# A change to a kernel

A Trainium2 kernel in raw Bass. Each change is traced through the code before it is run; then its result is given, and at the end why.

## The kernel

This version passes the check below. Parts that the changes do not touch are left out, as marked.

~~~python
from contextlib import ExitStack
import concourse.bass as bass
from concourse import mybir
ALU = mybir.AluOpType
ACT = mybir.ActivationFunctionType
AX = mybir.AxisListType.X
F32 = mybir.dt.float32
F32R = mybir.dt.float32r
BF16 = mybir.dt.bfloat16
U32 = mybir.dt.uint32
P = 128
HALF = 512
# ... lines 13 to 18 left out
def counted(value):
    return not isinstance(value, int) or value > 0
def flamingo_gated_layer(nc, x, ctx, mask, g_xattn, g_ffn, Wq, bq, Wk, bk, Wv, bv, W2, scale, scale1, out):
    B, C, T = x.shape
    S = ctx.shape[2]
    HEADS, D = 16, C // 16
    CB = C // P
    QH = P // D
    QUADS = C // P
    NQ = B * QUADS
    SJ = S // P
    TH = T // HALF
    TC = HALF // P
    KC = T // P
# ... lines 33 to 39 left out
    inv_scr = nc.dram_tensor("inv_scr", [TH, QH, HALF], F32, kind="Internal").ap()
    qx_scr = nc.dram_tensor("qx_scr", [2, B, T], F32, kind="Internal").ap()
    kx_scr = nc.dram_tensor("kx_scr", [4, B, S], F32, kind="Internal").ap()
    ctxs = ExitStack()
    with ctxs:
        def sem(name, stack=ctxs):
            return stack.enter_context(nc.semaphore(name))
        def sb(name, shape, dt, stack=ctxs):
            return stack.enter_context(nc.sbuf_tensor(name, shape, dt))
# ... lines 49 to 51 left out
        ones = sb("ones", [P, D], F32)
        neg_half = sb("neg_half", [P, CB], F32)
# ... lines 54 to 96 left out
        ve2 = sb("ve2", [P, 1], F32)
        rs2 = sb("rs2", [P, 1], F32)
# ... lines 99 to 134 left out
        v_masked = sem("v_masked")
        v_stored = [sem(f"v_stored{i}") for i in range(STG)]
        qk_hi = sem("qk_hi")
# ... lines 138 to 144 stand in the diff
        negmax_done = sem("negmax_done")
        max_turned = sem("max_turned")
        max_copied = sem("max_copied")
# ... lines 148 to 154 stand in the diff
        den_copied = sem("den_copied")
# ... lines 156 to 164 stand in the diff
        ffn_done = sem("ffn_done")
        ffn_added = sem("ffn_added")
        out_stored = sem("out_stored")
        last_done = sem("last_done")
# ... lines 169 to 171 left out
        with ExitStack() as st:
            w_names = ("k", "v", "q")
            c_raw = sb("c_raw", [P, CB, S], F32, st)
# ... lines 175 to 179 left out
            with ExitStack() as su:
# ... lines 181 to 186 left out
                kc = sb("kc", [B, 2, 64], F32R, su)
                gl = sb("gl", [P, 4], F32, su)
                gt = sb("gt", [P, 4], F32, su)
            W2B = KC // B
# ... lines 191 to 194 left out
            w2big = sb("w2big", [P, T], F32, st)
            w2nan = sb("w2nan", [P, T], BF16, st)
        with ExitStack() as at:
# ... lines 198 to 203 stand in the diff
            for i in range(2):
# ... lines 205 to 211 stand in the diff
            res = [sb(f"res{i}", [P, T], F32, at) for i in range(2)]
            y = sb("y", [P, T], F32, at)
            big = sb("big", [P, T], F32, at)
            y8 = sb("y8", [P, T], BF16, at)
            isnan = sb("isnan", [P, T], BF16, at)
            y8_t = sb("y8_t", [P, KC, P], BF16, at)
            v_t = [sb(f"v_t{i}", [P, SJ, P], F32, at) for i in range(2)]
            s_bank, o_bank, d_bank, x_bank = bank[0:3], bank[3], bank[4], bank[5:8]
# ... lines 220 to 224 left out
            def slots_of_group(g):
                first = XLEAD + 4 * (g - G_MAX)
                return range(first, min(first + 4, NSLOT)) if g >= G_MAX else range(0)
# ... lines 228 to 233 left out
            def run_batches(eng, batch):
                batch(0, True)
                if B > 2:
# ... lines 237 to 243 stand in the diff
            def loads_of_parity(m, p):
                return 8 * (m - p) + 16
            def maxima_at(n, k):
# ... lines 247 to 253 stand in the diff
                if k in F_JOBS:
                    JOBS.append((F_JOBS[k], k))
            JOB_AT = {job: at_ for at_, job in enumerate(JOBS)}
            def x_bank_of(n, kind, k):
                return x_bank[(len(JOBS) * n + JOB_AT[kind, k]) % NB3]
            def quad_of_job(n, kind, k):
                if kind == "tile":
                    return maxima_at(n, k)[0]
                return {"ffn0": n - 2, "ffn1": n - 2, "max1": n, "max0": n + 1}[kind]
            def freed(n, kind, k):
                place, back = JOB_AT[kind, k], 0
                while True:
                    place -= NB3
                    if place < 0:
                        place, back = place + len(JOBS), back + 1
                    if back > 3:
                        return None, 0
                    was, slot = JOBS[place]
                    m = quad_of_job(n - back, was, slot)
                    if not real(m):
                        continue
                    if was == "tile":
                        return max_done, 2 * NSLOT * m + 2 * (maxima_at(0, slot)[2] + 1)
                    if was in ("ffn0", "ffn1"):
                        return ffn_added, 2 * m + (was == "ffn1") + 1
                    return max_copied, 2 * m + (was == "max1") + 1
# ... lines 280 to 286 stand in the diff
                for n in range(NQ + 2):
                    period(n, n % 2)
            with nc.Block() as block:
                @block.gpsimd
                def _(pool):
                    def invert_std(b):
                        pool.wait_ge(ve_done, b + 1)
                        nc.gpsimd.tensor_tensor(rstd[:, :], ve[:, :], neg_half[:, :], ALU.pow).then_inc(rstd_done, 1)
                    def batch(b, more):
                        for e in range(2 * GK):
                            if e == GK and more:
                                invert_std(b + 1)
                            pool.wait_ge(qk_hi, b * 2 * GK + e + 1)
                            if counted(32 * (b * (2 * GK // STG) + e // STG)):
                                pool.wait_ge(qk_stored[e % STG], 32 * (b * (2 * GK // STG) + e // STG))
# ... lines 302 to 339 stand in the diff
                                       base=0, pattern=[[-1, P]], channel_multiplier=1).then_inc(ident_done, 1)
                    pool.memset(ones[:, :], 1.0).then_inc(ident_done, 1)
                    pool.memset(neg_half[:, :], -0.5).then_inc(ident_done, 1)
# ... lines 343 to 348 left out
                def _(sp):
                    def load_mask(b):
                        sp.dma_start(m_b[:, :], mask[b, 0, :].partition_broadcast(P)).then_inc(m_loaded, 16)
                    def batch(b, more):
                        if not more:
                            sp.wait_ge(clo_done, B * CB)
                            stack_k(0, 0)
# ... lines 356 to 362 stand in the diff
                            if not more and g == G - 4:
                                set_max(0, 0, 0)
# ... lines 365 to 371 stand in the diff
                            if GK <= g < GK + GV:
                                j = g - GK
                                sp.wait_ge(v_masked, b * GV + j + 1)
                                dst = v_scr[bass.ds(b * QUADS, QUADS), j * P:(j + 1) * P, :].rearrange("q s d -> s q d")
                                src = stage[:, g % STG].rearrange("p (q d) -> p q d", q=QUADS)
# ... lines 377 to 379 left out
                            s = slice((gg % 2) * HALF, (gg % 2 + 1) * HALF)
                            sp.wait_ge(qk_lo, b * 2 * GK + e + 1)
                            for part, src in ((0, stage_hi), (1, stage_lo)):
                                sp.dma_start(to[part, bass.ds(b * C + (gg // 2) * P, P), s],
                                             src[:, e % STG].bitcast(F32)).then_inc(qk_stored[e % STG], 16)
                    def wait_stored(b):
                        for i in range(STG):
# ... lines 387 to 410 stand in the diff
                        sp.dma_start(v_t[p][:, :, :], v_scr[bass.ds(m, 1), :, :].rearrange("o (j s) d -> s (o j) d", s=P)).then_inc(v_loaded[p], 16)
                    def move_den(m, th):
                        sp.wait_ge(den_copied, 2 * m + th + 1)
                        sp.dma_start(den_c[:, :], den[0:P:D, :]).then_inc(den_moved, 16)
                    def move_inv(m, th):
                        sp.wait_ge(inv_done, 2 * (2 * m + th + 1))
# ... lines 417 to 428 stand in the diff
                    def turn_y8(m):
                        sp.wait_ge(norm_done, NORM_STEPS * (m + 1))
                        if counted(m):
                            sp.wait_ge(ffn_done, 2 * m)
                        sp.dma_start_transpose(y8_t[:, :, :], y8[:, :]).then_inc(y8_turned, 16)
                    def set_max(m, th, p):
                        sp.wait_ge(max_copied, 2 * m + th + 1)
                        sp.dma_start(q_st[p][KX:KS, th, :, :].bitcast(F32), max_rows[:, :].bitcast(F32)).then_inc(max_set, 16)
                    def turn_last():
                        for h in range(2):
                            sp.wait_ge(last_done, 10 + F8_STEPS * (h + 1))
                            if h == 0:
                                sp.wait_ge(ffn_done, 2 * LAST)
                            sp.dma_start_transpose(y8_t[:, 4 * h:4 * h + 4, :], y8[:, h * HALF:(h + 1) * HALF]).then_inc(last_turned[h], 16)
                    def store_last(p):
                        for h in range(2):
                            s = slice(h * HALF, (h + 1) * HALF)
                            sp.wait_ge(ffn_added, 2 * LAST + h + 1)
                            sp.dma_start(out_rows[bass.ds(LAST * P, P), s], res[p][:, s]).then_inc(half_stored[h], 16)
                    def load_res(m, p):
                        if counted(16 * (m - 1)):
                            sp.wait_ge(out_stored, 16 * (m - 1))
                        sp.dma_start(res[p][:, :], x_rows[bass.ds(m * P, P), :]).then_inc(res_loaded[p], 16)
                    def store(m, p):
                        sp.wait_ge(ffn_added, 2 * (m + 1))
                        sp.dma_start(out_rows[bass.ds(m * P, P), :], res[p][:, :]).then_inc(out_stored, 16)
# ... lines 455 to 461 stand in the diff
                        if ordinary(n - 2):
                            turn_y8(n - 2)
                        if ordinary(n - 1):
                            move_inv(n - 1, 1)
                        if real(n):
                            set_max(n, 1, p)
                        if ordinary(n - 1):
                            spread_inv(n - 1, 1)
                        if real(n):
# ... lines 471 to 476 stand in the diff
                            store(n - 2, p)
                        if real(n):
                            move_inv(n, 0)
                        if real(n + 1):
                            set_max(n + 1, 0, 1 - p)
                        if real(n):
                            spread_inv(n, 0)
                        if n == LAST:
# ... lines 485 to 500 left out
                    sp.dma_start(qx_scr.rearrange("r b t -> b r t"), qx[:, :, :].bitcast(F32)).then_inc(stored, 16)
                    sp.dma_start(kx_scr[0], kx[:, :].bitcast(F32)).then_inc(stored, 16)
                    for r in range(1, 4):
                        sp.dma_start(kx_scr[r].rearrange("b (u v) -> b u v", v=64),
                                     kc[:, min(r, 2) - 1, :].bitcast(F32).unsqueeze(1).broadcast_to((B, S // 64, 64))).then_inc(stored, 16)
                    run_batches(sp, batch)
                    run_periods(period)
                    sp.wait_ge(out_stored, 16 * LAST)
# ... lines 509 to 511 left out
                def _(act):
# ... lines 513 to 573 left out
                                copy_max(-1, 0, 0, 55)
                    def exp(n, k):
                        c, h = k // QH, k % QH
# ... lines 577 to 593 stand in the diff
                    def copy_max(n, m, th, k):
                        act.wait_ge(max_turned, 2 * m + th + 1)
                        if counted(16 * (2 * m + th)):
                            act.wait_ge(max_set, 16 * (2 * m + th))
                        nc.scalar.activation(max_rows[:, :], x_bank_of(n, f"max{th}", k)[0:2 * QH * TC, 0:P],
                                             ACT.Copy).then_inc(max_copied, 1)
                    def scale_rstd(m):
                        act.wait_ge(rs2_done, m + 1)
                        nc.scalar.activation(rss[:, :], scl[:, :], ACT.Copy, scale=rs2[:, 0:1]).then_inc(norm_done, 1)
                        act.wait_ge(norm_done, NORM_STEPS * m + 7)
                        nc.scalar.activation(nb2[:, :], mv2[:, 0:1], ACT.Copy, scale=rss[:, 1:2]).then_inc(norm_done, 1)
                    def normalize_last(m, p):
                        act.wait_ge(rs2_done, m + 1)
                        nc.scalar.activation(rss[:, :], scl[:, :], ACT.Copy, scale=rs2[:, 0:1]).then_inc(last_normed, 1)
# ... lines 608 to 614 left out
                    def normalize(m, p):
                        act.wait_ge(norm_done, NORM_STEPS * m + 8)
                        nc.scalar.activation(y[:, :], res[p][:, :], ACT.Identity, bias=nb2[:, 0:1],
                                             scale=rss[:, 0:1]).then_inc(norm_done, 1)
# ... lines 619 to 651 left out
                def _(pe):
                    def turn_w(n):
                        pe.wait_ge(w_loaded[n], 16)
                        for cb in range(CB):
# ... lines 656 to 659 left out
                            for ob in range(CB):
                                last = nc.tensor.transpose(w_bank(n, cb)[:, ob * P:(ob + 1) * P],
# ... lines 662 to 676 left out
                    def batch(b, more):
                        for g in range(G):
# ... lines 679 to 685 left out
                            for cb in range(CB):
# ... lines 687 to 699 left out
                                for n, (a, m) in enumerate(pairs):
                                    last = nc.tensor.matmul(acc, a, m, start=(cb == 0 and n == 0),
                                                            stop=(cb == CB - 1 and n == 2))
                                if cb == CB - 1:
                                    last.then_inc(group_done, 1)
                                if not more and cb < len(slots_of_group(g)):
                                    slot(-1, 1, slots_of_group(g)[cb])
                    def scores(n, p, k):
                        th, j, h = k // 32, k % 32 // QH, k % QH
                        if j == 0 and h == 0:
                            pe.wait_ge(max_set, 16 * (2 * n + th + 1))
                        if counted(NSLOT * n + k - NB3 + 1):
                            pe.wait_ge(exp_done, NSLOT * n + k - NB3 + 1)
                        else:
                            pe.wait_ge(evacuated, (B - 1) * G + 4 * NB_LAST + k + 1)
                        nc.tensor.matmul(s_bank_of(n, k)[:, :], k_st[p][0:KS, h, j * P:(j + 1) * P],
                                         q_st[p][0:KS, th, h, :], start=True, stop=True).then_inc(scores_ready, 1)
                    def wait_bank(n, kind, k):
                        free, count = freed(n, kind, k)
                        if free is not None and counted(count):
# ... lines 720 to 727 stand in the diff
                        nc.tensor.matmul(x_bank_of(n, "tile", k)[:, :], q_st[p][0:KX, th, h, tc * P:(tc + 1) * P],
                                         k_st[p][0:KX, h, sh * HALF:(sh + 1) * HALF],
                                         start=True, stop=True).then_inc(x_ready, 1)
                    def times_v(m, p, c):
                        th, j = c // SJ, c % SJ
# ... lines 733 to 736 left out
                        if j == 0:
                            if counted(2 * m + th):
                                pe.wait_ge(o_copied, 2 * m + th)
                        pe.wait_ge(exp_done, NSLOT * m + QH * (c + 1))
                        for h in range(QH):
                            last = nc.tensor.matmul(o_bank[D * h:D * (h + 1), :], v_t[p][:, j, D * h:D * (h + 1)],
# ... lines 743 to 756 stand in the diff
                        for c in (2 * SJ - 2, 2 * SJ - 1):
                            for h in range(QH):
                                last = nc.tensor.matmul(d_bank[D * h:D * (h + 1), :], ones[:, :], probs[:, c % PR, h, :],
                                                        start=False, stop=(c == 2 * SJ - 1))
                        last.then_inc(den_done, 1)
                    def ffn_last(n):
                        for part in range(2):
                            pe.wait_ge(last_turned[part], 16)
                            for half, at_ in ((0, FFN_AT[0]), (1, FFN_AT[1])):
                                if part == 0:
                                    wait_bank(n, f"ffn{half}", at_)
                                for kc in range(4 * part, 4 * part + 4):
                                    last = nc.tensor.matmul(x_bank_of(n, f"ffn{half}", at_)[:, :], y8_t[:, kc, :],
                                                            w2q[:, kc, half * HALF:(half + 1) * HALF],
                                                            start=(kc == 0), stop=(kc == KC - 1))
                                if part == 1:
                                    last.then_inc(ffn_done, 1)
                    def turn_max(n, k, m, th):
                        pe.wait_ge(negmax_done, 3 * (2 * m + th + 1))
# ... lines 776 to 817 stand in the diff
                        if n - 2 == LAST:
                            ffn_last(n)
                    pe.wait_ge(ident_done, 4)
                    pe.wait_ge(ident_copied, 1)
                    pe.wait_ge(mask_loaded, 32)
                    nc.tensor.transpose(bank[3][:, 0:B * SJ], m_nat[:, :], ident_f[0:B * SJ, 0:B * SJ]).then_inc(m_turned, 1)
# ... lines 824 to 827 left out
                def _(dve):
# ... lines 829 to 833 left out
                    def evacuate(b, g, more):
# ... lines 835 to 841 left out
                        if GK <= g < GK + GV:
                            nc.vector.tensor_tensor(to, acc, bias_v[:, :], ALU.add).then_inc(evacuated, 1)
                        else:
                            bias, m, gg = (bias_k, m_b, g) if g < GK else (bias_q, m_bs, g - GK - GV)
                            s = slice((gg % 2) * HALF, (gg % 2 + 1) * HALF)
                            nc.vector.scalar_tensor_tensor(to, acc, bias[:, gg // 2:gg // 2 + 1], m[:, s],
                                                           ALU.add, ALU.mult).then_inc(evacuated, 1)
                    def round_w2(b):
                        dve.wait_ge(w2_loaded, 16 * (b + 1))
                        for a in range(W2B):
                            wf = w2f[:, a]
                            q = w2q[:, bass.ds(b * W2B + a, 1), :].rearrange("p a n -> p (a n)")
                            done = (b * W2B + a) * (F8_STEPS + 1)
                            nc.vector.tensor_scalar(wf, wf, scl1[:, 0:1], None, ALU.mult).then_inc(w2_chain, 1)
                            for step in range(F8_STEPS):
                                dve.wait_ge(w2_chain, done + step + 1)
                                f8_step(step, wf, w2big[:, :], q, w2nan[:, :]).then_inc(w2_chain, 1)
                            dve.wait_ge(w2_chain, done + F8_STEPS + 1)
# ... lines 860 to 958 left out
                    def maximum(n, m, i, k):
# ... lines 960 to 964 left out
                        at = h * TC + tc
                        nc.vector.tensor_reduce(part_max[:, th, sh, at:at + 1], x_bank_of(n, "tile", k)[:, :], AX,
                                                ALU.max).then_inc(max_done, 2)
                    def negate_max(m, th):
                        done = 3 * (2 * m + th)
                        dve.wait_ge(max_done, 2 * NSLOT * m + 2 * 32 * (th + 1))
                        dve.wait_ge(init_done, 1)
                        if counted(done):
                            dve.wait_ge(negmax_done, done)
                        nc.vector.tensor_tensor(row_max[:, :], part_max[:, th, 0], part_max[:, th, 1], ALU.max).then_inc(negmax_done, 1)
                        dve.wait_ge(negmax_done, done + 1)
# ... lines 976 to 978 left out
                        nc.vector.tensor_scalar(neg_max[:, 0:R], row_max[:, :], -1.0, None, ALU.mult).then_inc(negmax_done, 1)
                        dve.wait_ge(negmax_done, done + 2)
                        nc.vector.scalar_tensor_tensor(neg_max[:, R:2 * R], row_max[:, :], -1.0, neg_max[:, 0:R].bitcast(F32),
                                                       ALU.mult, ALU.subtract).then_inc(negmax_done, 1)
                    def invert(m, th):
                        done = 2 * (2 * m + th)
# ... lines 985 to 988 left out
                        dve.wait_ge(inv_done, done + 1)
                        dve.wait_ge(tm_loaded, 16 * TH * (m + 1))
                        nc.vector.scalar_tensor_tensor(inv_c[:, :], inv_c[:, :], g1[:, 0:1], tm_c[:, th], ALU.mult,
                                                       ALU.mult).then_inc(inv_done, 1)
                    def norm(m, p, step):
                        x1 = res[p]
                        dve.wait_ge(norm_done, NORM_STEPS * m + step)
# ... lines 996 to 999 left out
                        elif step == 5:
                            if counted(m):
                                dve.wait_ge(rs2_done, m)
                            ins = nc.vector.tensor_scalar(ve2[:, :], mv2[:, 1:2], EPS, None, ALU.add)
                        else:
                            if step == 12:
                                dve.wait_ge(y8_turned, 16 * m)
                            ins = f8_step(step - 9, y[:, :], big[:, :], y8[:, :], isnan[:, :])
                        ins.then_inc(norm_done, 1)
                    def add_ffn(n, m, p, half, k):
                        s = slice(half * HALF, (half + 1) * HALF)
                        dve.wait_ge(ffn_done, 2 * m + half + 1)
                        nc.vector.scalar_tensor_tensor(res[p][:, s], x_bank_of(n, f"ffn{half}", k)[:, :], g2[:, 0:1],
                                                       res[p][:, s], ALU.mult, ALU.add).then_inc(ffn_added, 1)
                    def finish_last(m, p):
                        x1 = res[p]
# ... lines 1016 to 1022 stand in the diff
                        nc.vector.tensor_tensor(x1[:, a], x1[:, a], y[:, a], ALU.add).then_inc(last_done, 1)
                        dve.wait_ge(last_done, 2)
                        nc.vector.bn_stats(st2[:, 0], x1[:, a]).then_inc(last_done, 1)
# ... lines 1026 to 1032 stand in the diff
                        dve.wait_ge(last_done, 6)
                        nc.vector.tensor_tensor(x1[:, b], x1[:, b], y[:, b], ALU.add).then_inc(last_done, 1)
                        dve.wait_ge(last_done, 7)
                        nc.vector.bn_stats(st2[:, 1], x1[:, b]).then_inc(last_done, 1)
                        dve.wait_ge(last_done, 8)
                        nc.vector.bn_aggr(mv2[:, :], st2[:, :, :]).then_inc(last_done, 1)
                        dve.wait_ge(last_done, 9)
                        dve.wait_ge(rs2_done, m)
                        nc.vector.tensor_scalar(ve2[:, :], mv2[:, 1:2], EPS, None, ALU.add).then_inc(last_done, 1)
                    def round_last(m):
                        for h in range(2):
                            s = slice(h * HALF, (h + 1) * HALF)
                            dve.wait_ge(last_normed, 3 + h)
                            for step in range(F8_STEPS):
                                dve.wait_ge(last_done, 10 + F8_STEPS * h + step)
                                if step == 3:
                                    dve.wait_ge(y8_turned, 16 * m)
                                f8_step(step, y[:, s], big[:, s], y8[:, s], isnan[:, s]).then_inc(last_done, 1)
                    NORM_AT = {43: (2, 3), 44: (4,), 45: (5,), 59: (9, 10)}
                    NORM_AT_2 = {3: (11,), 11: (12,), 19: (13, 14)}
                    def slot(n, p, k):
                        m, odd, i = maxima_at(n, k)
                        if real(m):
                            maximum(n, m, i, k)
                        if k == 19 and real(n):
# ... lines 1058 to 1067 stand in the diff
                            invert(n, 0)
                        if ordinary(n - 1):
                            for step in NORM_AT.get(k, ()):
                                norm(n - 1, 1 - p, step)
                        if ordinary(n - 2):
                            for step in NORM_AT_2.get(k, ()):
                                norm(n - 2, p, step)
                    def period(n, p):
                        for k in range(NSLOT):
# ... lines 1077 to 1104 left out
~~~

## The check

Each version is built for the chip and then run in the instruction-level simulator with its race detector on. The run must end, and the outputs must be finite and agree with the reference within bounds. A version can fail by a data race, a semaphore race, a deadlock, NaN or inf, wrong values, a read of memory that it has not written, or a refusal by the build. The simulator fills memory that was never written with NaN and refuses most reads of bytes that still belong to an earlier tile. The race detector takes semaphore waits and drains, with what follows from them, as order. Queue order serves between TensorE's matmuls and transposes, except in the row-tile case below; on another engine it does not order a compute instruction's write after an earlier compute instruction's read, whatever the distance. It also counts as data races, when nothing orders them, two engines on one PSUM bank and 32-partition quadrant, reads included; two matmuls from different row tiles of one tiling mode into one bank and quadrant; and two Pool instructions in which different Q7 cores both read or both write the same 16 partitions, the cores being counted from each operand's start partition. A wait on an engine's compute instruction covers its earlier compute instructions. Most reads of SBUF or PSUM bytes last written under another tensor's name are refused, padding included.

## Change 1, to the kernel above

~~~diff
--- before.py
+++ after.py
@@ -138,7 +138,8 @@
         qk_lo = sem("qk_lo")
         qk_stored = [sem(f"qk_stored{i}") for i in range(STG)]
         init_done = sem("init_done")
-        stacked = [sem(f"stacked{i}") for i in range(TH)]
+        k_stacked = sem("k_stacked")
+        q_stacked = [sem(f"q_stacked{i}") for i in range(TH)]
         v_loaded = [sem(f"v_loaded{i}") for i in range(2)]
         x_ready = sem("x_ready")
         max_done = sem("max_done")
@@ -148,7 +149,7 @@
         max_set = sem("max_set")
         scores_ready = sem("scores_ready")
         exp_done = sem("exp_done")
-        pair_done = sem("pair_done")
+        sum_done = sem("sum_done")
         pv_done = sem("pv_done")
         den_done = sem("den_done")
         o_copied = sem("o_copied")
@@ -156,9 +157,10 @@
         den_moved = sem("den_moved")
         inv_done = sem("inv_done")
         inv_moved = sem("inv_moved")
-        inv_spread = sem("inv_spread")
+        inv_spread = [sem(f"inv_spread{i}") for i in range(TH)]
         tm_loaded = sem("tm_loaded")
         res_loaded = [sem(f"res_loaded{i}") for i in range(2)]
+        half_weighed = sem("half_weighed")
         norm_done = sem("norm_done")
         rs2_done = sem("rs2_done")
         y8_turned = sem("y8_turned")
@@ -198,6 +200,20 @@
             NSLOT = 2 * SJ * QH
             KX, KS = 98, 100
             PR = 4
+            GROUPS = ((0, 1, 2), (3, 4, 5), (6, 7))
+            NG = TH * len(GROUPS)
+            ADDS_AT = {}
+            for gi, blocks in enumerate(GROUPS):
+                for place in range(1, len(blocks)):
+                    ADDS_AT[blocks[place]] = (gi, blocks[0] if place == 1 else None)
+            ADDED = {}
+            ADDS = 0
+            for j_ in range(SJ):
+                if j_ in ADDS_AT:
+                    ADDS += 2
+                    ADDED[j_] = ADDS
+                else:
+                    ADDED[j_] = ADDS + 2
             XLEAD = 19
             NB3 = 3
             k_st, q_st = [], []
@@ -205,7 +221,7 @@
                 k_st.append(sb(f"k_st{i}", [P, QH, S], F32R, at))
                 q_st.append(sb(f"q_st{i}", [P, TH, QH, HALF], F32R, at))
             probs = sb("probs", [P, PR, QH, HALF], F32, at)
-            pair_sum = sb("pair_sum", [P, 2, QH, HALF], F32, at)
+            group_sum = sb("group_sum", [P, 2, QH, HALF], F32, at)
             o_raw = sb("o_raw", [P, TH, HALF], F32, at)
             den = sb("den", [P, HALF], F32, at)
             inv_b = sb("inv_b", [P, TH, HALF], F32, at)
@@ -237,7 +253,7 @@
                     with eng.Fori(1, B - 1) as b:
                         batch(b, True)
                 batch(B - 1, False)
-            STACK_DMAS = (8, 4)
+            STACK_DMAS = 4
             NORM_STEPS = 15
             def real(n):
                 return not isinstance(n, int) or 0 <= n < NQ
@@ -247,7 +263,9 @@
                 return (n + 1, 1, k - XLEAD) if k >= XLEAD else (n, 0, k + NSLOT - XLEAD)
             def s_bank_of(n, k):
                 return s_bank[(NSLOT * n + k) % NB3]
-            F_JOBS = {23: "max1", 34: "ffn0", 50: "ffn1", 55: "max0"}
+            F_JOBS = {23: "max1", 31: "ffn0", 47: "ffn1", 55: "max0"}
+            DEN_AT = {19: 0, 35: 1, 43: 2, 59: 3}
+            DEN_AFTER = {3: 4, 11: 5}
             JOBS = []
             for k in range(NSLOT):
                 JOBS.append(("tile", k))
@@ -280,7 +298,7 @@
             def tile_of_max(i):
                 return i // 32, i % 32 // 8, i % 8 // 2, i % 2
             LAST = NQ - 1
-            FFN_AT = (34, 50)
+            FFN_AT = (31, 47)
             def ordinary(m):
                 return real(m) and m != LAST
             def run_periods(period):
@@ -302,38 +320,57 @@
                             g = e if e < GK else e + GV
                             nc.gpsimd.tensor_tensor(stage_lo[:, e % STG], stage[:, g % STG], stage_hi[:, e % STG].bitcast(F32),
                                                     ALU.subtract).then_inc(qk_lo, 1)
-                    def add_pair(n, r):
-                        a = 2 * r % PR
-                        if counted(SJ * n + r - 1):
-                            pool.wait_ge(den_done, SJ * n + r - 1)
-                        for h in range(QH):
-                            pool.wait_ge(exp_done, NSLOT * n + 2 * QH * r + QH + h + 1)
-                            nc.gpsimd.tensor_tensor(pair_sum[:, r % 2, h], probs[:, a, h], probs[:, a + 1, h],
-                                                    ALU.add).then_inc(pair_done, 1)
-                    def weigh(m):
-                        if counted(NORM_STEPS * m):
-                            pool.wait_ge(norm_done, NORM_STEPS * m)
-                        pool.wait_ge(o_copied, 2 * (m + 1))
-                        pool.wait_ge(inv_spread, 16 * 2 * (m + 1))
-                        nc.gpsimd.tensor_tensor(y[:, :], o_raw[:, :, :].rearrange("p a t -> p (a t)"),
-                                                inv_b[:, :, :].rearrange("p a t -> p (a t)"), ALU.mult).then_inc(norm_done, 1)
+                    def add_block(n, c, half):
+                        th, j = c // SJ, c % SJ
+                        gi, opening = ADDS_AT[j]
+                        r = th * len(GROUPS) + gi
+                        hs = slice(2 * half, 2 * half + 2)
+                        if opening is not None and half == 0 and counted(NG * n + r - 1):
+                            pool.wait_ge(den_done, NG * n + r - 1)
+                        pool.wait_ge(exp_done, NSLOT * n + QH * c + 2 * half + 2)
+                        if opening is None:
+                            pool.wait_ge(sum_done, ADDS * (TH * n + th) + ADDED[j] - 4 + half + 1)
+                            before = group_sum[:, r % 2, hs]
+                        else:
+                            before = probs[:, (th * SJ + opening) % PR, hs]
+                        nc.gpsimd.tensor_tensor(group_sum[:, r % 2, hs], before, probs[:, c % PR, hs],
+                                                ALU.add).then_inc(sum_done, 1)
+                    def weigh(m, th):
+                        pool.wait_ge(o_copied, 2 * m + th + 1)
+                        pool.wait_ge(inv_spread[th], 16 * (m + 1))
+                        if th == 0:
+                            if m > 0:
+                                pool.wait_ge(norm_done, NORM_STEPS * (m - 1) + 13)
+                            done = half_weighed
+                        else:
+                            if m > 0:
+                                pool.wait_ge(norm_done, NORM_STEPS * m)
+                            done = norm_done
+                        nc.gpsimd.tensor_tensor(y[:, th * HALF:(th + 1) * HALF], o_raw[:, th], inv_b[:, th],
+                                                ALU.mult).then_inc(done, 1)
                     def add_residual(m, p):
+                        pool.wait_ge(half_weighed, m + 1)
                         pool.wait_ge(norm_done, NORM_STEPS * m + 1)
                         pool.wait_ge(res_loaded[p], loads_of_parity(m, p))
                         nc.gpsimd.tensor_tensor(res[p][:, :], res[p][:, :], y[:, :], ALU.add).then_inc(norm_done, 1)
+                    def invert_std_2(m):
+                        if m == LAST:
+                            pool.wait_ge(last_done, 10)
+                        else:
+                            pool.wait_ge(norm_done, NORM_STEPS * m + 6)
+                        nc.gpsimd.tensor_tensor(rs2[:, :], ve2[:, :], neg_half[:, 0:1], ALU.pow).then_inc(rs2_done, 1)
                     def period(n, p):
-                        for r in range(SJ):
-                            if real(n) and (n, r) != (LAST, SJ - 1):
-                                add_pair(n, r)
-                            if r == 3 and ordinary(n - 1):
-                                weigh(n - 1)
+                        for c in range(2 * SJ):
+                            for half in range(2):
+                                if real(n) and c % SJ in ADDS_AT and (n, c) != (LAST, 2 * SJ - 1):
+                                    add_block(n, c, half)
+                                if (c, half) == (SJ + 2, 0) and real(n - 1):
+                                    invert_std_2(n - 1)
+                            if c == 2 and ordinary(n - 1):
+                                weigh(n - 1, 0)
+                            if c == SJ - 1 and ordinary(n - 1):
+                                weigh(n - 1, 1)
                                 add_residual(n - 1, 1 - p)
-                            if r == 4 and real(n - 1):
-                                if n - 1 == LAST:
-                                    pool.wait_ge(last_done, 10)
-                                else:
-                                    pool.wait_ge(norm_done, NORM_STEPS * (n - 1) + 6)
-                                nc.gpsimd.tensor_tensor(rs2[:, :], ve2[:, :], neg_half[:, 0:1], ALU.pow).then_inc(rs2_done, 1)
                     pool.memset(ident_f[:, :], 0.0).then_inc(ident_done, 1)
                     pool.wait_ge(ident_done, 1)
                     pool.affine_select(out=ident_f[:, :], in_=ident_f[:, :], compare_op=ALU.not_equal, fill=1.0,
@@ -356,7 +393,8 @@
                         for g in range(G):
                             if not more and g == 4:
                                 sp.wait_ge(xlo_done, B * CB)
-                                stack_q(0, 0)
+                                stack_q(0, 0, 0)
+                                stack_q(0, 1, 0)
                             if not more and g == GK + GV:
                                 sp.wait_ge(w2_done, B)
                                 load_v(0, 0)
@@ -365,7 +403,8 @@
                             if not more and g == G - 2:
                                 sp.wait_ge(group_done, B * G)
                                 stack_k(1, 1)
-                                stack_q(1, 1)
+                                stack_q(1, 0, 1)
+                                stack_q(1, 1, 1)
                             if g == GK and more:
                                 sp.wait_ge(evacuated, b * G + GK)
                                 load_mask(b + 1)
@@ -387,24 +426,27 @@
                             sp.wait_ge(v_stored[i], 16 * (b + 1) * (GV // STG))
                             sp.wait_ge(qk_stored[i], 32 * (b + 1) * (2 * GK // STG))
                     def stack_k(m, p):
-                        if m % QUADS == 0:
-                            wait_stored(m // QUADS)
                         if m == 0:
+                            wait_stored(0)
                             sp.wait_ge(stored, 16 * 5)
                         if counted(NSLOT * (m - 1)):
                             sp.wait_ge(scores_ready, NSLOT * (m - 1))
                             sp.wait_ge(x_ready, NSLOT * (m - 1))
                         k_part = [k_scr[part, bass.ds(m * P, P), :].rearrange("(h d) s -> d h s", d=D) for part in range(2)]
                         for at_, part in ((0, 0), (D, 1), (2 * D, 0)):
-                            sp.dma_start(k_st[p][at_:at_ + D, :, :].bitcast(F32), k_part[part]).then_inc(stacked[0], 16)
-                        sp.dma_start(k_st[p][96:KS, :, :].bitcast(F32), kx_scr[:, bass.ds(m // QUADS, 1), :].broadcast_to((4, QH, S))).then_inc(stacked[0], 16)
-                    def stack_q(m, p):
+                            sp.dma_start(k_st[p][at_:at_ + D, :, :].bitcast(F32), k_part[part]).then_inc(k_stacked, 16)
+                        sp.dma_start(k_st[p][96:KS, :, :].bitcast(F32), kx_scr[:, bass.ds(m // QUADS, 1), :].broadcast_to((4, QH, S))).then_inc(k_stacked, 16)
+                    def stack_q(m, th, p):
+                        if m > 0 and m % QUADS == 0 and th == 0:
+                            wait_stored(m // QUADS)
+                        if m >= 2:
+                            sp.wait_ge(scores_ready, NSLOT * (m - 2) + 32 * (th + 1))
+                            sp.wait_ge(x_ready, NSLOT * (m - 1))
                         q_part = [q_scr[part, bass.ds(m * P, P), :].rearrange("(h d) (a t) -> d a h t", d=D, a=TH) for part in range(2)]
-                        for th in range(TH):
-                            for at_, part in ((0, 0), (D, 0), (2 * D, 1)):
-                                sp.dma_start(q_st[p][at_:at_ + D, th, :, :].bitcast(F32), q_part[part][:, th]).then_inc(stacked[th], 16)
-                            row = qx_scr[:, bass.ds(m // QUADS, 1), th * HALF:(th + 1) * HALF]
-                            sp.dma_start(q_st[p][96:98, th, :, :].bitcast(F32), row.broadcast_to((2, QH, HALF))).then_inc(stacked[th], 16)
+                        for at_, part in ((0, 0), (D, 0), (2 * D, 1)):
+                            sp.dma_start(q_st[p][at_:at_ + D, th, :, :].bitcast(F32), q_part[part][:, th]).then_inc(q_stacked[th], 16)
+                        row = qx_scr[:, bass.ds(m // QUADS, 1), th * HALF:(th + 1) * HALF]
+                        sp.dma_start(q_st[p][96:98, th, :, :].bitcast(F32), row.broadcast_to((2, QH, HALF))).then_inc(q_stacked[th], 16)
                     def load_v(m, p):
                         if counted(2 * SJ * (m - 1)):
                             sp.wait_ge(pv_done, 2 * SJ * (m - 1))
@@ -417,12 +459,15 @@
                         sp.dma_start(inv_scr[th].rearrange("h (u v) -> (h u) v", u=D), inv_c[:, :]).then_inc(inv_moved, 16)
                     def spread_inv(m, th):
                         sp.wait_ge(inv_moved, 16 * (2 * m + th + 1))
-                        if counted(NORM_STEPS * (m - 1) + 1):
+                        if m > 0 and th == 0:
+                            sp.wait_ge(half_weighed, m)
+                        if m > 0 and th == 1:
                             sp.wait_ge(norm_done, NORM_STEPS * (m - 1) + 1)
-                        sp.dma_start(inv_b[:, th, :], inv_scr[th].unsqueeze(1).broadcast_to((QH, D, HALF))).then_inc(inv_spread, 16)
+                        sp.dma_start(inv_b[:, th, :], inv_scr[th].unsqueeze(1).broadcast_to((QH, D, HALF))).then_inc(inv_spread[th], 16)
                     def load_tm(m):
                         if counted(16 * 2 * m):
-                            sp.wait_ge(inv_spread, 16 * 2 * m)
+                            sp.wait_ge(inv_spread[0], 16 * m)
+                            sp.wait_ge(inv_spread[1], 16 * m)
                         for th in range(TH):
                             row = mask[m // QUADS, :, th * HALF:(th + 1) * HALF]
                             sp.dma_start(tm_c[:, th, :], row.broadcast_to((QH, HALF))).then_inc(tm_loaded, 16)
@@ -455,7 +500,7 @@
                     def period(n, p):
                         if n > 0 and real(n + 1):
                             stack_k(n + 1, 1 - p)
-                            stack_q(n + 1, 1 - p)
+                            stack_q(n + 1, 1, 1 - p)
                         if ordinary(n - 1):
                             move_den(n - 1, 1)
                             load_res(n - 1, 1 - p)
@@ -471,6 +516,8 @@
                             load_tm(n)
                         if real(n + 1):
                             load_v(n + 1, 1 - p)
+                        if real(n) and real(n + 2):
+                            stack_q(n + 2, 0, p)
                         if real(n):
                             move_den(n, 0)
                         if ordinary(n - 2):
@@ -577,17 +624,20 @@
                         if h == 0:
                             if counted(2 * SJ * n + c - PR + 1):
                                 act.wait_ge(pv_done, 2 * SJ * n + c - PR + 1)
-                            if counted(SJ * n + c // 2 - PR // 2 + 1):
-                                act.wait_ge(pair_done, QH * SJ * n + QH * (c // 2 - PR // 2 + 1))
+                            was = 2 * SJ * n + c - PR
+                            if was >= 0:
+                                act.wait_ge(sum_done, ADDS * (was // SJ) + ADDED[was % SJ])
                         act.wait_ge(scores_ready, NSLOT * n + k + 1)
                         nc.scalar.activation(probs[:, c % PR, h, :], s_bank_of(n, k)[:, :], ACT.Exp).then_inc(exp_done, 1)
                     def copy_o(m, th):
                         act.wait_ge(pv_done, 2 * SJ * m + SJ * (th + 1))
-                        if counted(NORM_STEPS * (m - 1) + 1):
+                        if m > 0 and th == 0:
+                            act.wait_ge(half_weighed, m)
+                        if m > 0 and th == 1:
                             act.wait_ge(norm_done, NORM_STEPS * (m - 1) + 1)
                         nc.scalar.activation(o_raw[:, th], o_bank[:, :], ACT.Copy).then_inc(o_copied, 1)
                     def copy_den(m, th):
-                        act.wait_ge(den_done, SJ * m + 4 * (th + 1))
+                        act.wait_ge(den_done, NG * m + len(GROUPS) * (th + 1))
                         if counted(16 * (2 * m + th)):
                             act.wait_ge(den_moved, 16 * (2 * m + th))
                         nc.scalar.activation(den[:, :], d_bank[:, :], ACT.Copy).then_inc(den_copied, 1)
@@ -720,8 +770,10 @@
                             pe.wait_ge(free, count)
                     def scores_for_max(n, k, m, p, i):
                         th, h, tc, sh = tile_of_max(i)
+                        if i == 0:
+                            pe.wait_ge(k_stacked, 16 * STACK_DMAS * (m + 1))
                         if i % 32 == 0:
-                            pe.wait_ge(stacked[th], 16 * STACK_DMAS[th] * (m + 1))
+                            pe.wait_ge(q_stacked[th], 16 * STACK_DMAS * (m + 1))
                         if m == 0 and i == 0:
                             pe.wait_ge(evacuated, (B - 1) * G)
                         wait_bank(n, "tile", k)
@@ -743,14 +795,14 @@
                                                     probs[:, c % PR, h, :], start=(j == 0), stop=(j == SJ - 1))
                         last.then_inc(pv_done, 1)
                     def denominators(m, r):
-                        th, i = r // 4, r % 4
+                        th, i = r // len(GROUPS), r % len(GROUPS)
                         if i == 0:
                             if counted(2 * m + th):
                                 pe.wait_ge(den_copied, 2 * m + th)
-                        pe.wait_ge(pair_done, QH * SJ * m + QH * (r + 1))
+                        pe.wait_ge(sum_done, ADDS * (TH * m + th) + ADDED[GROUPS[i][-1]])
                         for h in range(QH):
-                            last = nc.tensor.matmul(d_bank[D * h:D * (h + 1), :], ones[:, :], pair_sum[:, r % 2, h, :],
-                                                    start=(i == 0), stop=(i == 3))
+                            last = nc.tensor.matmul(d_bank[D * h:D * (h + 1), :], ones[:, :], group_sum[:, r % 2, h, :],
+                                                    start=(i == 0), stop=(i == len(GROUPS) - 1))
                         last.then_inc(den_done, 1)
                     def denominators_last():
                         pe.wait_ge(exp_done, NSLOT * (LAST + 1))
@@ -776,42 +828,38 @@
                         wait_bank(n, f"max{th}", k)
                         nc.tensor.matmul(x_bank_of(n, f"max{th}", k)[:, 0:P], neg_max[:, :], ident_r[:, :], start=True,
                                          stop=True).then_inc(max_turned, 1)
-                    def ffn(n, k, m, half, kcs):
-                        if 0 in kcs:
-                            pe.wait_ge(y8_turned, 16 * (m + 1))
-                            wait_bank(n, f"ffn{half}", k)
-                        for kc in kcs:
+                    def ffn(n, k, m, half):
+                        pe.wait_ge(y8_turned, 16 * (m + 1))
+                        wait_bank(n, f"ffn{half}", k)
+                        for kc in range(KC):
                             last = nc.tensor.matmul(x_bank_of(n, f"ffn{half}", k)[:, :], y8_t[:, kc, :],
                                                     w2q[:, kc, half * HALF:(half + 1) * HALF],
                                                     start=(kc == 0), stop=(kc == KC - 1))
-                        if KC - 1 in kcs:
-                            last.then_inc(ffn_done, 1)
+                        last.then_inc(ffn_done, 1)
                     def slot(n, p, k):
                         m, odd, i = maxima_at(n, k)
+                        if real(n):
+                            scores(n, p, k)
                         if real(m):
                             scores_for_max(n, k, m, (p + odd) % 2, i)
-                        if real(n):
-                            scores(n, p, k)
-                        if k == 23 and real(n):
-                            turn_max(n, k, n, 1)
-                        if k == 55 and real(n + 1):
-                            turn_max(n, k, n + 1, 0)
-                        for half, at_ in ((0, FFN_AT[0]), (1, FFN_AT[1])):
-                            if k in (at_, at_ + 1) and ordinary(n - 2):
-                                ffn(n, at_, n - 2, half, range(4 * (k - at_), 4 * (k - at_) + 4))
                         if k % 4 == 3:
                             if k >= 7 and real(n):
                                 times_v(n, p, (k - 7) // 4)
                             if k < 7 and real(n - 1):
                                 times_v(n - 1, 1 - p, 15)
-                        if k % 8 == 3:
-                            if k >= 19 and real(n):
-                                denominators(n, (k - 19) // 8)
-                            if k < 19 and real(n - 1):
-                                if n - 1 == LAST and k == 11:
-                                    denominators_last()
-                                else:
-                                    denominators(n - 1, 6 + k // 8)
+                        if k in DEN_AT and real(n):
+                            denominators(n, DEN_AT[k])
+                        if k in DEN_AFTER and real(n - 1):
+                            if (n - 1, DEN_AFTER[k]) == (LAST, NG - 1):
+                                denominators_last()
+                            else:
+                                denominators(n - 1, DEN_AFTER[k])
+                        if k == 23 and real(n):
+                            turn_max(n, k, n, 1)
+                        if k == 55 and real(n + 1):
+                            turn_max(n, k, n + 1, 0)
+                        if k in FFN_AT and ordinary(n - 2):
+                            ffn(n, k, n - 2, FFN_AT.index(k))
                     def period(n, p):
                         for k in range(NSLOT):
                             slot(n, p, k)
@@ -1016,7 +1064,7 @@
                         a, b = slice(0, HALF), slice(HALF, T)
                         dve.wait_ge(norm_done, NORM_STEPS * m)
                         dve.wait_ge(o_copied, 2 * m + 1)
-                        dve.wait_ge(inv_spread, 16 * (2 * m + 1))
+                        dve.wait_ge(inv_spread[0], 16 * (m + 1))
                         nc.vector.tensor_tensor(y[:, a], o_raw[:, 0], inv_b[:, 0], ALU.mult).then_inc(last_done, 1)
                         dve.wait_ge(last_done, 1)
                         dve.wait_ge(res_loaded[p], loads_of_parity(m, p))
@@ -1026,7 +1074,7 @@
                         dve.wait_ge(pv_done, 2 * SJ * (m + 1))
                         nc.vector.scalar_tensor_tensor(y[:, b], o_bank[:, :], g1[:, 0:1], m_b[:, b], ALU.mult,
                                                        ALU.mult).then_inc(last_done, 1)
-                        dve.wait_ge(den_done, SJ * (m + 1))
+                        dve.wait_ge(den_done, NG * (m + 1))
                         nc.vector.reciprocal(inv_b[:, 1], d_bank[:, :]).then_inc(last_done, 1)
                         dve.wait_ge(last_done, 5)
                         nc.vector.tensor_tensor(y[:, b], y[:, b], inv_b[:, 1], ALU.mult).then_inc(last_done, 1)
@@ -1058,10 +1106,8 @@
                             negate_max(n, 1)
                         if k == 51 and real(n + 1):
                             negate_max(n + 1, 0)
-                        if k == 35 and real(n - 2):
-                            add_ffn(n, n - 2, p, 0, 34)
-                        if k == 51 and real(n - 2):
-                            add_ffn(n, n - 2, p, 1, 50)
+                        if k in FFN_AT and real(n - 2):
+                            add_ffn(n, n - 2, p, FFN_AT.index(k), k)
                         if k == 23 and ordinary(n - 1):
                             invert(n - 1, 1)
                         if k == 55 and real(n):
~~~

### Trace

**Step 1. Hunks in order.**
- Semaphores: `stacked[th]` becomes `k_stacked` and `q_stacked[th]`. `pair_done` becomes `sum_done`, `inv_spread` becomes two semaphores, and `half_weighed` is new.
- Constants: `GROUPS`, `NG`, `ADDS_AT`, `ADDED`, `ADDS`. `pair_sum` becomes `group_sum`, same shape. `STACK_DMAS` is 4.
- `F_JOBS` and `FFN_AT` move the ffn jobs to 31 and 47. `DEN_AT` and `DEN_AFTER` place the denominators.
- Pool: `add_block`, split `weigh`, `invert_std_2`, new period order.
- SP: `stack_q` takes one half; first halves load two quads ahead; `wait_stored` moves; `spread_inv` and `load_tm` waits change.
- ACT: `exp`, `copy_o`, `copy_den` waits.
- PE: stack waits, denominators, whole `ffn`, slot order.
- DVE: `finish_last` waits and `add_ffn` slots.

**Step 2. Constants.** The slot arithmetic (`th = k // 32`, `(k - 7) // 4`, quad 15th chunk) fits QH=4, SJ=8, NSLOT=64. `ADDS_AT` is 1:(0,0), 2:(0,None), 4:(1,3), 5:(1,None), 7:(2,6). `ADDED` for j=0..7 is 2,2,4,6,6,8,10,10. `ADDS` is 10 and `NG` is 6.

**Step 3. Are the probs slots released correctly?** `exp` for chunk c waits for `ADDED[was % SJ]`. With was=0 the value is 2, both halves of block 1's add, which reads block 0. With was=3 it is 6 (block 4's add), and with was=6 it is 10 (block 7's add). Each is the last Pool reader. In the last quad the skipped add is c=15, while the largest `was` is chunk 11 there, so no wait wants the absent count. `pv_done` still covers TensorE's reads.

**Step 4. Pool adds.** Half 0 reads heads 0 and 1 and waits exp_done at `QH*c+2`; half 1 waits for +4. A continuing add at j=2 waits for 1 or 2, the opening adds of the same halves; j=5 (8-4) waits 5 or 6, again the opening ones. Slot r%2 was last read by denominators r-2, whose count is NG*n+r-1, exactly the wait; NG is even, so parity carries across quads. Both operands start at partition 0, so each Q7 core keeps its partitions.

**Step 5. Denominators.** Groups wait for 4, 8, 10 within each half. The first trip is r=0 at k=19, then 35, 43, 59, and next period's 3 and 11. Group r=3 opens `d_bank` after `den_copied` 2m+1; `copy_den` waits 6m+3 and 6m+6. For LAST, r=4 runs at k=3 and `denominators_last` at k=11 with chunks 14 and 15, which are group (6,7). `finish_last` waits NG*16 or its like, and six increments per quad reach it.

**Step 6. Can adds, exps and denominators close a cycle?** Exp of chunk 4 needs block 1's add, which needs den_done 6n-1: r=4 at k=3. Chunk 7 (k=28) needs r=1's opening, hence r=5 at k=11. Chunk 10 (k=40) needs r=0, at 19. Chunk 12 (k=48) needs r=1, at 35. Chunk 15 (k=60) needs r=2, at 43. Chunk 2 of the next period needs r=3, at 59. Every dependency is earlier in PE order.

**Step 7. Pool's other work.** `weigh(n-1,0)` after c=2 waits for step 12 of quad n-2, at DVE k=11, before exp must have more than blocks 0 to 3. `weigh(n-1,1)` after c=7 needs `spread_inv(n-1,1)`, which follows `set_max(n,1)`, fed by k=23. Pool stalled there withholds block 9's add, needed only at k=48. `invert_std_2` between halves of block 10 waits for DVE k=45; exps up to k=55 need no later add. For n=NQ it waits `last_done` 10 without adds. No cycle.

**Step 8. Is y free for the first half?** The wait is `NORM_STEPS * (m - 1) + 13`, so DVE steps 13 and 14, that is f8 steps 4 and 5, may still run. Whether they touch y depends on `f8_step`, whose body is left out. Printed lines show y8 first guarded at f8 step 3, and that step is covered by the count 13. A read of y in step 4 or 5 would be a data race. Nothing printed shows one, but this stays the open risk. The second half waits 15m.

**Step 9. o_raw and inv_b halves.** `copy_o(m,0)` and `spread_inv(m,0)` wait `half_weighed` m, increased by `weigh(m-1,0)`. The th=1 forms wait for norm_done 15(m-1)+1, increased by `weigh(m-1,1)`. `add_residual` waits on both. `load_tm(m)` waits 16m on each spread semaphore, so tm_c and, through tm_loaded, inv_scr remain ordered. `finish_last` waits `inv_spread[0]` for 16(m+1) and norm_done 15m, which covers the older reader of inv_b's second half.

**Step 10. stack_q two ahead.** In period n, `stack_q(n+2,0,p)` overwrites th=0 rows 0 to 97 of q_st[p]. Its waits are scores_ready 64n+32 (scores k=0..31) and x_ready 64(n+1) (all quad n tiles), so both readers finished. For th=1, quad n+1 waits 64(n-1)+64. Coverage: prologue loads quads 0 and 1; period 0 adds (2,0), period 1 adds (2,1) and (3,0); the last th=0 load is period 13 for NQ=16. Rows 98 and 99 belong to `set_max`.

**Step 11. Can two stackings share a semaphore in flight?** The DMA page warns that later DMAs can fill an earlier count. Before `stack_q(n+2,0)` issues, scores 31 of period n has run, and PE passed the quad n+1 wait on `q_stacked[0]` at k=19. For th=1, the i=32 wait sits at k=51 of the earlier period, before scores_ready reaches its end. `stack_k(m)` waits for period m-2's end, past k=19. In the prologue group_done B*G precedes quad 1 stacking. Distinct.

**Step 12. Moved wait_stored.** `stack_q(4,0)` in period 2 precedes `stack_k(4)` and `load_v(4)` in period 3 on SP; `stack_k(0)` keeps its own.

**Step 13. Does SP block on itself?** The new wait needs PE k=31. Before it on SP stand `turn_y8(n-2)` and `set_max(n,1)`; scores 31 precedes ffn in its slot. `move_den(n,0)` needs k=43 afterwards.

**Step 14. x banks.** Slot order is still tile, then max or ffn, matching `JOBS`. ffn0 is index 33, ffn1 50: residues 0 and 2, so `ffn_last`'s two open groups use different banks. `freed` for the last ffn0 returns ffn1 of period NQ, its bank's real last user. DVE's `add_ffn` at 31 follows the tile maximum, and its ffn needs y8 from DVE k=19. max turns after times_v need only exp 20 and 52, already implied.

**Step 15. Weighing.** No printed line breaks. The riskiest new access is `weigh(m,0)` writing y's first half, closed by the wait for 13 only if f8 steps 4 and 5 leave y alone. Next is the early q_st load, closed by `scores_ready, NSLOT * (m - 2) + 32 * (th + 1)`. The forecast is a pass; a data race on y would be the first alternative.

Verdict before the run: it passes the check (chance of passing: 82 in 100).

### Result

The version passed the check. It also gave the right result on a Trainium2 chip.

## Why change 1 passed

A near version failed with a semaphore race:

~~~text
SemaphoreRace: SP (I-2898) increments semaphore 174:inv_spread from 16 to 32 and is not ordered after Pool (I-333)'s wait for it >= 16, which can be met by SP (I-2877) (incremented it to 16) and also by this update: on hardware the wait may pass after either.
~~~

From that version to this one:

~~~diff
--- before.py
+++ after.py
@@ -158,5 +158,5 @@
         inv_done = sem("inv_done")
         inv_moved = sem("inv_moved")
-        inv_spread = sem("inv_spread")
+        inv_spread = [sem(f"inv_spread{i}") for i in range(TH)]
         tm_loaded = sem("tm_loaded")
         res_loaded = [sem(f"res_loaded{i}") for i in range(2)]
@@ -338,5 +338,5 @@
                     def weigh(m, th):
                         pool.wait_ge(o_copied, 2 * m + th + 1)
-                        pool.wait_ge(inv_spread, 16 * (2 * m + th + 1))
+                        pool.wait_ge(inv_spread[th], 16 * (m + 1))
                         if th == 0:
                             if m > 0:
@@ -464,8 +464,9 @@
                         if m > 0 and th == 1:
                             sp.wait_ge(norm_done, NORM_STEPS * (m - 1) + 1)
-                        sp.dma_start(inv_b[:, th, :], inv_scr[th].unsqueeze(1).broadcast_to((QH, D, HALF))).then_inc(inv_spread, 16)
+                        sp.dma_start(inv_b[:, th, :], inv_scr[th].unsqueeze(1).broadcast_to((QH, D, HALF))).then_inc(inv_spread[th], 16)
                     def load_tm(m):
                         if counted(16 * 2 * m):
-                            sp.wait_ge(inv_spread, 16 * 2 * m)
+                            sp.wait_ge(inv_spread[0], 16 * m)
+                            sp.wait_ge(inv_spread[1], 16 * m)
                         for th in range(TH):
                             row = mask[m // QUADS, :, th * HALF:(th + 1) * HALF]
@@ -1064,5 +1065,5 @@
                         dve.wait_ge(norm_done, NORM_STEPS * m)
                         dve.wait_ge(o_copied, 2 * m + 1)
-                        dve.wait_ge(inv_spread, 16 * (2 * m + 1))
+                        dve.wait_ge(inv_spread[0], 16 * (m + 1))
                         nc.vector.tensor_tensor(y[:, a], o_raw[:, 0], inv_b[:, 0], ALU.mult).then_inc(last_done, 1)
                         dve.wait_ge(last_done, 1)
~~~

`weigh(m, 0)` now needs only the first spread, where the passing kernel's `weigh` waited for both (`16 * 2 * (m + 1)`). That splitting makes a shared counter dangerous.

In the near version `weigh(m, th)` waited `inv_spread, 16 * (2 * m + th + 1)`, which is 16 for m=0, th=0. `spread_inv(0, 0)` raises it to 16 and `spread_inv(0, 1)` to 32; for m=0 neither printed guard makes the second wait for Pool. The message names these: Pool's wait for >= 16, SP's update to 16, and SP's update from 16 to 32. The rule that a wait must not be open to different increments comes from the message. The DMA page adds that a wait on a shared semaphore can be filled by another DMA's early engine completions, so Pool could read `inv_b[:, 0]` before all of it has landed (not run on the chip).

Here `pool.wait_ge(inv_spread[th], 16 * (m + 1))` counts one half only. The next increment of `inv_spread[0]` waits `half_weighed` >= m+1, raised by `weigh(m, 0)`; that of `inv_spread[1]` waits `norm_done` >= 15m+1, raised by `weigh(m, 1)`. In the original, `finish_last`'s odd count 16(2m+1) was safe because `ordinary(n - 1)` gives LAST no second spread.

The trace in hindsight. The forecast was right. Step 9 decides it: it states the two guards, `half_weighed` m and norm_done 15(m-1)+1, but uses them for buffer reuse and never asks whether the other half's DMA could meet Pool's wait. Step 11 asks that question, only for the stacking semaphores `q_stacked` and `k_stacked`. So the danger the near version shows was closed by facts stated, not tested.

Step 8 rested on the unprinted body of `f8_step`; the pass settles that doubt for the checker's run. The prologue part of step 11 leans on unprinted slot placement, and "NQ=16" in step 10 and "NG*16 or its like" in step 5 are guesses at an unprinted shape. The denominator and add schedule in steps 3 to 6 recounts correctly.

To carry over. When a consumer that waited for both DMAs of a pair is split to wait for each, check that no other DMA can raise the semaphore it waits on before that wait has passed, unless that raise is ordered after the increments that the wait counts; an own semaphore per half, with its next increment ordered after the consumer, closes it.
